# A change to a kernel

A Trainium2 kernel in raw Bass. Each change is traced through the code before it is run; then its result is given, and at the end why.

## The inputs

From the reference program:

~~~python
kernel_name = 'mk_prb_d1_jaxref_r4_3e92ba'
~~~

The reference program's inputs, by name, type and shape:

~~~text
L0_attn_u: float32 [16, 1024, 256]
L0_attn_in_proj_w: float32 [1156, 256]
L0_attn_conv_w: float32 [640, 4]
L0_attn_conv_b: float32 [640]
L0_attn_dt_bias: float32 [4]
L0_attn_A_log: float32 [4]
L0_attn_D: float32 [4]
L0_attn_x_norm_w: float32 [256]
L0_attn_x_norm_b: float32 [256]
L0_attn_rms_w: float32 [512]
L0_attn_out_proj_w: float32 [256, 512]
L0_ffn_w_gate: float32 [704, 256]
L0_ffn_w_up: float32 [704, 256]
L0_ffn_w_down: float32 [256, 704]
~~~

## The kernel

This version passes the check below. Parts that the changes do not touch are left out, as marked.

~~~python
from contextlib import ExitStack
import concourse.bass as bass
from concourse import mybir
F32 = mybir.dt.float32
U32 = mybir.dt.uint32
ALU = mybir.AluOpType
ACT = mybir.ActivationFunctionType
AX = mybir.AxisListType
P = 128
TILES = 4
BLOCK = P * TILES
HALVES = 2
TAPS = 4
# ... lines 14 to 19 left out
class Place:
    def __init__(self, seq, off):
        self.seq, self.off = seq, off
    def count(self, per, extra):
        return self.seq * (HALVES * per) + (self.off * per + extra)
    def plus(self, n):
        return Place(self.seq, self.off + n)
class Signal:
    def __init__(self, sem, per, unit=1):
        self.sem, self.per, self.unit = sem, per, unit
        self.credit = per * unit
    def at(self, place, n=None):
        n = self.per - 1 if n is None else n
        return self.sem, place.count(self.per * self.unit, (self.per + n + 1) * self.unit)
class Banks:
    def __init__(self, filled, setup, jobs):
        self.filled_sem = filled
        self.slot, self.per = {}, [0] * len(filled)
        self.order = [[name for name, b in jobs if b == bank] for bank in range(len(filled))]
        self.read_by = {}
# ... lines 40 to 53 stand in the diff
        b, i = self.slot[name]
        return self.filled_sem[b], place.count(self.per[b], self.before[b] + i + 1)
    def emptied(self, place, *name):
        b, i = self.slot[name]
        signal, ahead, n = self.read_by[self.order[b][i - 1]]
        return signal.at(place.plus(ahead - (i == 0)), n)
    def setup_filled(self, n):
        b, i = self.setup[n]
        return self.filled_sem[b], i + 1
def build(nc, u, in_proj_w, conv_w, conv_b, dt_bias, A_log, D_skip, x_norm_w, x_norm_b, rms_w,
          out_proj_w, w_gate, w_up, w_down, out):
    SEQS, LEN, DIM = u.shape
    INNER = out_proj_w.shape[1]
    HEADS = A_log.shape[0]
    FF = w_gate.shape[0]
    CONV = conv_w.shape[0]
    STATE = (CONV - INNER) // 2
    KT = DIM // P
    ZT = INNER // P
    XT = CONV // P
    assert LEN == HALVES * BLOCK and INNER == HEADS * P and HEADS == ZT and 2 * STATE == P
    MT = ZT + XT + 1
# ... lines 76 to 83 left out
    with ExitStack() as ctx:
# ... lines 85 to 94 left out
        after = sb("after", [P, P])
# ... lines 96 to 103 left out
        d_bc = sb("d_bc", [P, HEADS])
# ... lines 105 to 123 left out
        u2n = sb("u2n", [P, TILES, DIM])
# ... lines 125 to 128 left out
        u2t = sb("u2t", [P, KT, BLOCK])
        xqt = sb("xqt", [P, KT, BLOCK])
        dtr = sb("dtr", [P, TILES * HEADS])
        dtn = sb("dtn", [P, TILES * HEADS])
        dte = sb("dte", [P, TILES * HEADS])
        dtw = sb("dtw", [P, TILES * HEADS])
        dtl = sb("dtl", [P, TILES * HEADS])
# ... lines 136 to 142 left out
        zs = arena[:, 3 * part:3 * part + ZT * BLOCK].rearrange("p (m i) -> p m i", m=ZT)
        xraw = sb("xraw", [P, HALVES, XT, TAPS - 1 + BLOCK])
        xc = sb("xc", [P, XT, BLOCK])
        ct = sb("ct", [STATE, BLOCK])
        xd = sb("xd", [P, ZT, BLOCK])
# ... lines 148 to 152 left out
        state = sb("state", [STATE, 2, HEADS, P])
        kept = sb("kept", [STATE, HEADS, P])
        g = sb("g", [P, 2, HEADS, P])
        gsq = sb("gsq", [P, 2, HEADS, P])
# ... lines 157 to 159 left out
        hv = sb("hv", [P, 2, FF])
        he = sb("he", [P, 2, FF])
        hs = sb("hs", [P, 2, HB])
        hrs = sb("hrs", [P, 2, HB])
# ... lines 164 to 197 stand in the diff
        a_down = a_up + FT * DIM
        a_end = a_down + 2 * FF
        raw_in = arena[:, a_in:a_out].rearrange("p (m d) -> p m d", m=MT)
# ... lines 201 to 206 left out
        assert a_end <= 4 * part and max(a_end - a_gate, MT * DIM) <= HALVES * XT * (TAPS - 1 + BLOCK)
        moves = []
        for k in range(KT):
            for m0 in range(0, MT, 4):
                ms = range(m0, min(m0 + 4, MT))
                n = (min(m0 * P + 4 * P, DT0 + HEADS)) - m0 * P
                moves.append(([raw_in[:, m, k * P:(k + 1) * P] for m in ms], n, P,
                              win_t[:, k, m0 * P:m0 * P + n]))
            for raw, c0 in ((raw_gate, 0), (raw_up, FF)):
                for m0 in range(0, FT, 4):
                    ms = range(m0, min(m0 + 4, FT))
                    n = min(m0 * P + 4 * P, FF) - m0 * P
                    moves.append(([raw[:, m, k * P:(k + 1) * P] for m in ms], n, P,
                                  wgu_t[:, k, c0 + m0 * P:c0 + m0 * P + n]))
        for k0 in range(0, ZT, 2):
            moves.append(([raw_out[:, m, k * P:(k + 1) * P] for k in (k0, k0 + 1) for m in range(2)],
# ... lines 223 to 227 left out
        bank = Banks([sem(f"bank{b}_filled") for b in range(8)],
                     [n % 8 for n in range(len(moves) + 1)], jobs)
        def signal(name, per, unit=1):
            return Signal(sem(name), per, unit)
# ... lines 232 to 250 left out
        u2n_done = signal("u2n_done", 1)
# ... lines 252 to 259 left out
        minus_abs_done = signal("minus_abs_done", 1)
        one_plus_done = signal("one_plus_done", 1)
# ... lines 262 to 264 left out
        tap_done = signal("tap_done", XT * (TAPS - 1))
# ... lines 266 to 279 left out
        yd_done = signal("yd_done", TILES)
        g_done = signal("g_done", TILES)
        state_done = signal("state_done", TILES)
        xc_round = signal("xc_round", 1)
        u2t_done = signal("u2t_done", KT)
        xqt_done = signal("xqt_done", KT)
        dte_done = signal("dte_done", 1)
        dtl_done = signal("dtl_done", 1)
# ... lines 288 to 292 left out
        xc_done = signal("xc_done", XT)
        xd_done = signal("xd_done", ZT)
# ... lines 295 to 297 left out
        gsq_done = signal("gsq_done", TILES)
# ... lines 299 to 301 left out
        xq_done = signal("xq_done", 1)
# ... lines 303 to 311 left out
        bank.read_by = {("dt",): (dtr_done, 0, 0)}
# ... lines 313 to 336 left out
        def _(sp):
            for s in (loaded, stored, c_moved):
                sp.sem_inc(s.sem, s.credit)
# ... lines 340 to 349 left out
            def body(at, h, more):
                if more:
                    nxt = at.plus(1)
                    sp.wait_ge(*out_done.at(at.plus(-1)))
                    sp.sem_inc(waited, 1)
                    src = u_rows[at.seq, 1] if h == 0 else u_rows[at.seq + 1, 0]
                    sp.dma_start(u_in[:, (h + 1) % 2], src).then_inc(loaded.sem, 16)
                sp.wait_ge(*xc_done.at(at, 0))
                sp.sem_inc(waited, 1)
                sp.wait_ge(*ce_done.at(at.plus(-1)))
                sp.sem_inc(waited, 1)
                sp.wait_ge(*bank.filled(at.plus(-1), "score", TILES - 1))
                sp.dma_start(ct[:, :], xc[STATE:P, XT - 1, :]).then_inc(c_moved.sem, 16)
                sp.wait_ge(*out_done.at(at))
                sp.sem_inc(waited, 1)
                sp.dma_start(out_rows[at.seq, h], o_sb[:, h]).then_inc(stored.sem, 16)
            blocks(sp, body)
            sp.wait_ge(*stored.at(Place(SEQS - 1, 1)))
# ... lines 368 to 374 stand in the diff
                b, i = bank.setup[n]
                if n >= 8:
                    pe.wait_ge(moved[n % 2], (n - 8) // 2 + 1)
                for q, src in enumerate(srcs):
                    mm = nc.tensor.transpose(banks[b][0:rows, q * P:(q + 1) * P], src, ident[:, :])
                mm.then_inc(bank.filled_sem[b], 1)
            b, i = bank.setup[len(moves)]
# ... lines 382 to 384 left out
            nc.tensor.matmul(banks[b][:, 0:HEADS], ones[0:HEADS, :], diag4[:, :], start=True, stop=True).then_inc(bank.filled_sem[b], 1)
            pe.wait_ge(moved[0], (len(moves) + 1) // 2 + 1)
            def turn(at, name, source, ready):
                for k in range(KT):
                    pe.wait_ge(*ready.at(at))
                    pe.wait_ge(*bank.emptied(at.plus(-1), "next", name, k))
                    for t in range(TILES):
                        mm = nc.tensor.transpose(banks[bank.of("next", name, k)][:, t * P:(t + 1) * P],
                                                 source[:, t, k * P:(k + 1) * P], ident[:, :])
                    mm.then_inc(bank.filled_sem[bank.of("next", name, k)], 1)
            def in_proj(at, name, col, m):
                b = bank.of(name, m)
                pe.wait_ge(*bank.emptied(at, name, m))
                for k in range(KT):
                    mm = nc.tensor.matmul(banks[b][:, :], win_t[:, k, col:col + P], u2t[:, k, :],
                                          start=(k == 0), stop=(k == KT - 1))
                mm.then_inc(bank.filled_sem[b], 1)
            def ffn_up(at, t):
                for j in range(2):
                    for name, c0 in (("gate", j * FH), ("up", FF + j * FH)):
                        b = bank.of(name, t, j)
                        pe.wait_ge(*bank.emptied(at, name, t, j))
                        for k in range(KT):
                            mm = nc.tensor.matmul(banks[b][:, 0:FH], xqt[:, k, t * P:(t + 1) * P],
                                                  wgu_t[:, k, c0:c0 + FH], start=(k == 0), stop=(k == KT - 1))
                        mm.then_inc(bank.filled_sem[b], 1)
# ... lines 411 to 416 stand in the diff
                for t in range(TILES):
                    for k in range(KT):
                        mm = nc.tensor.matmul(banks[bank.of("dt")][:, t * HEADS:(t + 1) * HEADS],
                                              u2t[:, k, t * P:(t + 1) * P], win_t[:, k, DT0:DT0 + HEADS],
                                              start=(k == 0), stop=(k == KT - 1))
# ... lines 422 to 429 stand in the diff
                    b = bank.of("seg", t)
                    pe.wait_ge(*bank.emptied(at, "seg", t))
                    nc.tensor.matmul(banks[b][:, :], after[:, :], rows, start=True, stop=True).then_inc(bank.filled_sem[b], 1)
# ... lines 433 to 438 stand in the diff
                    cols = slice(t * P, (t + 1) * P)
                    b = bank.of("xtok", t)
                    pe.wait_ge(*xc_done.at(at))
                    pe.wait_ge(*bank.emptied(at, "xtok", t))
                    for m in range(ZT):
                        mm = nc.tensor.transpose(banks[b][:, m * P:(m + 1) * P], xc[:, m, cols], ident[:, :])
                    mm.then_inc(bank.filled_sem[b], 1)
                    b = bank.of("score", t)
                    pe.wait_ge(*c_moved.at(at))
                    pe.wait_ge(*bank.emptied(at, "score", t))
                    nc.tensor.transpose(banks[b][:, 0:P], xc[:, XT - 1, cols], ident[:, :])
                    nc.tensor.matmul(banks[b][:, P:2 * P], xc[0:STATE, XT - 1, cols], ct[:, cols],
                                     start=True, stop=True).then_inc(bank.filled_sem[b], 1)
                def scan_out(t):
# ... lines 453 to 466 left out
                    mm.then_inc(bank.filled_sem[b], 1)
                    b = bank.of("state", t)
                    pe.wait_ge(*bw_done.at(at, t))
                    pe.wait_ge(*bank.emptied(at, "state", t))
# ... lines 471 to 473 left out
                    mm.then_inc(bank.filled_sem[b], 1)
                def h_turn(t):
                    pe.wait_ge(*hq_done.at(at, t))
                    for part_, ks in ((0, range(0, 4)), (1, range(4, FT))):
                        b = bank.of("ht", t, part_)
                        pe.wait_ge(*bank.emptied(at, "ht", t, part_))
                        for q, k in enumerate(ks):
                            w = P if k < FT - 1 else FR
                            mm = nc.tensor.transpose(banks[b][0:w, q * P:(q + 1) * P],
                                                     hv[:, t % 2, k * P:k * P + w], ident[:, :])
                        mm.then_inc(bank.filled_sem[b], 1)
                def output(t):
                    b = bank.of("sumsq", t)
                    pe.wait_ge(*gsq_done.at(at, t))
                    pe.wait_ge(*bank.emptied(at, "sumsq", t))
                    for m in range(ZT):
                        mm = nc.tensor.matmul(banks[b][:, 0:1], gsq[:, t % 2, m], ones[:, 0:1],
                                              start=(m == 0), stop=(m == ZT - 1))
                    mm.then_inc(bank.filled_sem[b], 1)
                    b = bank.of("out", t)
                    pe.wait_ge(*bank.emptied(at, "out", t))
                    for m in range(ZT):
                        nc.tensor.matmul(banks[b][:, 0:DIM], g[:, t % 2, m], wout_t[:, m, :],
                                         start=(m == 0), stop=(m == ZT - 1))
                    pe.wait_ge(*ht_done.at(at, 2 * t + 1))
                    for k in range(FT):
                        w = P if k < FT - 1 else FR
# ... lines 501 to 518 stand in the diff
        def _(act):
            for s in (xc_round, u2t_done, xqt_done, dte_done, dtl_done, xraw_done, tap3_done, decay_done, carry_done, zs_done,
                      xc_done, xd_done, sg_done, hc_done, ht_done, gsq_done):
                act.sem_inc(s.sem, s.credit)
            for dst, src in ((xw_bc, x_norm_w), (xb_bc, x_norm_b), (rw_bc, rms_w), (d_bc, D_skip), (a_bc, A_log)):
# ... lines 524 to 529 left out
            act.activation(a_bc[:, :], a_bc[:, :], ACT.Exp).then_inc(a_exp, 1)
            for n, (srcs, width, rows, dst) in enumerate(moves):
                if n % 2:
                    act.wait_ge(*bank.setup_filled(n))
                    act.activation(dst, banks[bank.setup[n][0]][0:rows, 0:width], ACT.Copy).then_inc(moved[1], 1)
            def turned(at, name, dst, done, guard):
                for k in range(KT):
                    b = bank.of("next", name, k)
                    act.wait_ge(*bank.filled(at.plus(-1), "next", name, k))
                    if guard is not None:
                        act.wait_ge(*guard)
                    act.activation(dst[:, k, :], banks[b][:, :], ACT.Copy).then_inc(done.sem, 1)
            def x_round(at):
                act.wait_ge(*xe_done.at(at))
                act.activation(xe[:, :], xe[:, :], ACT.Relu, bias=round_bias[:, 0:1], scale=ROUND).then_inc(xc_round.sem, 1)
            def gates(at, t):
                for j in range(2):
                    b = bank.of("gate", t, j)
                    act.wait_ge(*bank.filled(at, "gate", t, j))
                    act.wait_ge(*(h_done.at(at, 2 * t - 2 + j) if t else h_done.at(at.plus(-1), 2 * TILES - 2 + j)))
                    act.activation(sg[:, j * FH:(j + 1) * FH], banks[b][:, 0:FH], ACT.Silu).then_inc(sg_done.sem, 1)
            act.wait_ge(consts_done, 4)
            x_round(start)
            turned(start, "u", u2t, u2t_done, None)
            turned(start, "q", xqt, xqt_done, None)
            def h_round(at, t):
# ... lines 556 to 565 stand in the diff
                    act.activation(xraw[:, 1, :, 0:TAPS - 1], xraw[:, 0, :, BLOCK:], ACT.Copy).then_inc(halo_done, 1)
                for n, m in enumerate(x_order):
                    b = bank.of("x", m)
                    act.wait_ge(*bank.filled(at, "x", m))
                    if n == 0:
                        act.wait_ge(*tap_done.at(at.plus(-1)))
                        act.wait_ge(*bank.filled(at.plus(-1), "score", TILES - 1))
                        act.wait_ge(*c_moved.at(at.plus(-1)))
                        act.wait_ge(*xd_done.at(at.plus(-1)))
                    act.activation(xraw[:, h, m, TAPS - 1:], banks[b][:, :], ACT.Identity,
# ... lines 576 to 581 stand in the diff
                    if t == 0:
                        act.wait_ge(*att_done.at(at.plus(-1)))
                        act.wait_ge(*bw_done.at(at.plus(-1)))
                        act.wait_ge(*ce_done.at(at.plus(-1)))
                        act.wait_ge(*kept_done.at(at.plus(-1)))
                    act.activation(decay[:, t].rearrange("p h i -> p (h i)"), banks[b][:, :], ACT.Exp).then_inc(decay_done.sem, 1)
# ... lines 588 to 614 stand in the diff
                        if t < 2:
                            act.wait_ge(*bank.filled(at.plus(-1), "out", TILES - 2 + t))
                        else:
                            act.wait_ge(*bank.filled(at, "out", t - 2))
                        c0 = (k0 - 4 * part_) * P
                        ins = act.activation(ht[0:rows, t % 2, k0:k1].rearrange("p k i -> p (k i)"),
                                             banks[b][0:rows, c0:c0 + (k1 - k0) * P], ACT.Copy)
                        if k1 != FT - 1:
# ... lines 623 to 638 stand in the diff
            for s in (rstd1_done, rstd2_done, xv_done, xq_done, da_done, da_upto_done, att_done, ce_done,
                      kept_done, hq_done, hv_done, rg_done):
                pool.sem_inc(s.sem, s.credit)
            pool.memset(raw_in[:, MT - 1], 0.0)
# ... lines 643 to 660 left out
            def roots(at):
                pool.wait_ge(*mv_done.at(at))
                pool.tensor_tensor(rstd1[:, :], ve[:, :], minus_half[:, 0:TILES], ALU.pow).then_inc(rstd1_done.sem, 1)
                pool.wait_ge(*var2_done.at(at))
                pool.tensor_tensor(rstd2[:, :], ve2[:, :], minus_half[:, 0:TILES], ALU.pow).then_inc(rstd2_done.sem, 1)
            def spread(x, n):
                return x.unsqueeze(2).broadcast_to((P, n, FP4))
            def x_over_scale(at):
                pool.wait_ge(*xscale_done.at(at))
                pool.wait_ge(*bank.filled(at.plus(-2), "next", "q", KT - 1))
                pool.tensor_tensor(xv[:, :].rearrange("p (b e) -> p b e", e=FP4),
                                   xn[:, :, :].rearrange("p t (b e) -> p (t b) e", e=FP4),
                                   spread(xrs[:, :], TILES * WB), ALU.mult).then_inc(xv_done.sem, 1)
            def x_times_scale(at):
                pool.wait_ge(*xround_done.at(at))
                v = xv[:, :].rearrange("p (b e) -> p b e", e=FP4)
                pool.tensor_tensor(v, v, spread(xs[:, :], TILES * WB), ALU.mult).then_inc(xq_done.sem, 1)
# ... lines 678 to 687 left out
            def h_times_scale(at, t):
                pool.wait_ge(*hround_done.at(at, t))
                v = hv[:, t % 2].rearrange("p (b e) -> p b e", e=FP4)
                pool.tensor_tensor(v, v, spread(hs[:, t % 2], HB), ALU.mult).then_inc(hq_done.sem, 1)
            def rms_root(at, t):
                pool.wait_ge(*rq_done.at(at, t))
                pool.tensor_tensor(rg[:, t % 2:t % 2 + 1], rq[:, t % 2:t % 2 + 1], minus_half[:, 0:1],
                                   ALU.pow).then_inc(rg_done.sem, 1)
            def body(at, h, more):
# ... lines 697 to 699 left out
                pool.wait_ge(*da_done.at(at))
                for t in range(TILES):
                    if t == 0:
# ... lines 703 to 709 stand in the diff
                    if t < 2:
                        pool.wait_ge(*bank.filled(at.plus(-1), "state", TILES - 2 + t))
                    else:
                        pool.wait_ge(*bank.filled(at, "state", t - 2))
                    pool.tensor_tensor(att[:, t % 2], decay[:, t], scm[:, t % 2].unsqueeze(1).broadcast_to((P, HEADS, P)),
                                       ALU.mult).then_inc(att_done.sem, 1)
                    pool.wait_ge(*carry_done.at(at, t))
                    pool.wait_ge(*c_moved.at(at))
# ... lines 718 to 723 stand in the diff
                                           carry[:, t, :, P - 1:P].broadcast_to((STATE, HEADS, P)),
# ... lines 725 to 743 stand in the diff
        def _(dve):
            for s in (stats_done, mv_done, var2_done, rstd12_done, xn_done, u2n_done, xamax_done, xs_done, xrs_done,
                      xscale_done, xe_done, xt_done, xround_done, dtr_done, minus_abs_done, one_plus_done, lost_done, dt_rest_done, dt_done, tap_done, h_done, hamax_done, hs_done, hrs_done,
                      hscale_done, he_done, htm_done, hround_done, xdt_done, scm_done, bw_done, rq_done, mix_done,
                      out_done, yd_done, g_done, state_done):
                dve.sem_inc(s.sem, s.credit)
# ... lines 750 to 774 left out
            dve.sem_inc(raw_ready, 1)
# ... lines 776 to 785 left out
            dve.sem_inc(raw_ready, 1)
            link(dve.tensor_tensor(raw_out, raw_out, nsq[:, MT:MT + 2].unsqueeze(2).broadcast_to((P, 2, INNER)), ALU.mult))
            link(dve.tensor_tensor(raw_out, raw_out, rw_bc[:, :].unsqueeze(1).broadcast_to((P, 2, INNER)), ALU.mult))
            dve.sem_inc(raw_ready, 1)
# ... lines 790 to 796 left out
            dve.sem_inc(raw_ready, 1)
            dve.wait_ge(a_exp, 1)
            link(dve.tensor_scalar(a_bc[:, :], a_bc[:, :], -1.0, None, ALU.mult))
            for n, (srcs, width, rows, dst) in enumerate(moves):
                if n % 2 == 0:
                    dve.wait_ge(*bank.setup_filled(n))
                    dve.tensor_copy(dst, banks[bank.setup[n][0]][0:rows, 0:width]).then_inc(moved[0], 1)
# ... lines 804 to 806 left out
            def norm_stats(at, h):
                dve.wait_ge(*loaded.at(at))
                for t in range(TILES):
                    dve.bn_stats(stats[:, t], u_in[:, h, t]).then_inc(stats_done.sem, 1)
                dve.wait_ge(*stats_done.at(at))
                dve.sem_inc(waited, 1)
                for t in range(TILES):
                    mm = dve.bn_aggr(mv[:, t], stats[:, t])
                mm.then_inc(rstd12_done.sem, 1)
                dve.wait_ge(*rstd12_done.at(at, 0))
                dve.tensor_scalar(ve[:, :], mv[:, :, 1], EPS, None, ALU.add).then_inc(mv_done.sem, 1)
            def norm_second(at):
                dve.wait_ge(*rstd1_done.at(at))
                dve.tensor_tensor(ve2[:, :], mv[:, :, 1], rstd1[:, :], ALU.mult).then_inc(xt_done.sem, 1)
                dve.wait_ge(*xt_done.at(at, 0))
                dve.tensor_tensor(ve2[:, :], ve2[:, :], rstd1[:, :], ALU.mult).then_inc(xt_done.sem, 1)
                dve.wait_ge(*xt_done.at(at, 1))
                dve.tensor_scalar(ve2[:, :], ve2[:, :], EPS, None, ALU.add).then_inc(var2_done.sem, 1)
            def norm_apply(at, h):
                dve.wait_ge(*xv_done.at(at.plus(-1)))
                for t in range(TILES):
                    ins = dve.tensor_scalar(xn[:, t], u_in[:, h, t], mv[:, t, 0:1], rstd1[:, t:t + 1], ALU.subtract, ALU.mult)
                ins.then_inc(xn_done.sem, 1)
                dve.wait_ge(*rstd2_done.at(at))
                dve.wait_ge(*xn_done.at(at))
                for t in range(TILES):
                    if t == 0 and h is not None:
                        pass
                    ins = dve.tensor_scalar(u2n[:, t], xn[:, t], rstd2[:, t:t + 1], None, ALU.mult)
                ins.then_inc(u2n_done.sem, 1)
            def x_scales(at):
                dve.tensor_reduce(xs[:, :], xn[:, :, :].rearrange("p t (b e) -> p (t b) e", e=FP4), AX.X, ALU.max,
                                  apply_absolute_value=True).then_inc(xamax_done.sem, 1)
                dve.wait_ge(*xamax_done.at(at))
                dve.tensor_scalar(xs[:, :], xs[:, :], SIXTH, 1e-12, ALU.mult, ALU.max).then_inc(xs_done.sem, 1)
                dve.wait_ge(*xs_done.at(at))
                dve.reciprocal(xrs[:, :], xs[:, :]).then_inc(xrs_done.sem, 1)
                dve.wait_ge(*xrs_done.at(at))
                dve.tensor_scalar(xrs[:, :], xrs[:, :], JUST_BELOW, None, ALU.mult).then_inc(xscale_done.sem, 1)
            def x_exponent(at):
                dve.wait_ge(*xv_done.at(at))
                dve.tensor_scalar(xe[:, :].bitcast(U32), xv[:, :].bitcast(U32), EXPONENT, None,
                                  ALU.bitwise_and).then_inc(xe_done.sem, 1)
# ... lines 850 to 862 left out
            def h_make(at, t):
                for j in range(2):
                    b = bank.of("up", t, j)
                    dve.wait_ge(*bank.filled(at, "up", t, j))
                    dve.wait_ge(*sg_done.at(at, 2 * t + j))
                    if j == 0:
                        if t < 2:
                            dve.wait_ge(*bank.filled(at.plus(-1), "ht", TILES - 2 + t, 1))
                        else:
                            dve.wait_ge(*bank.filled(at, "ht", t - 2, 1))
# ... lines 873 to 883 left out
            def h_exponent(at, t):
                dve.wait_ge(*hv_done.at(at, t))
                dve.tensor_scalar(he[:, t % 2].bitcast(U32), hv[:, t % 2].bitcast(U32), EXPONENT, None,
                                  ALU.bitwise_and).then_inc(he_done.sem, 1)
            def h_to_grid(at, t):
                dve.wait_ge(*hc_done.at(at, t))
                dve.scalar_tensor_tensor(out=hv[:, t % 2], in0=he[:, t % 2], scalar=ROUND, in1=hv[:, t % 2], op0=ALU.add,
                                         op1=ALU.add).then_inc(htm_done.sem, 1)
                dve.wait_ge(*htm_done.at(at, t))
                dve.scalar_tensor_tensor(out=hv[:, t % 2], in0=he[:, t % 2], scalar=ROUND, in1=hv[:, t % 2], op0=ALU.add,
                                         op1=ALU.subtract, reverse1=True).then_inc(hround_done.sem, 1)
            def body(at, h, more):
                nxt = at.plus(1)
                dve.wait_ge(*bank.filled(at, "dt"))
# ... lines 898 to 901 left out
                dve.scalar_tensor_tensor(out=dtn[:, :], in0=dtr[:, :], scalar=-1.0, in1=dtr[:, :], op0=ALU.mult,
                                         op1=ALU.min).then_inc(minus_abs_done.sem, 1)
                dve.wait_ge(*dte_done.at(at))
                dve.tensor_scalar(dtw[:, :], dte[:, :], 1.0, None, ALU.add).then_inc(one_plus_done.sem, 1)
                dve.wait_ge(*one_plus_done.at(at))
                dve.scalar_tensor_tensor(out=dtn[:, :], in0=dtw[:, :], scalar=-1.0, in1=dte[:, :], op0=ALU.add,
                                         op1=ALU.subtract).then_inc(lost_done.sem, 1)
                dve.wait_ge(*lost_done.at(at))
                dve.scalar_tensor_tensor(out=dtr[:, :], in0=dtr[:, :], scalar=0.0, in1=dtn[:, :], op0=ALU.max,
                                         op1=ALU.subtract).then_inc(dt_rest_done.sem, 1)
                dve.wait_ge(*dt_rest_done.at(at))
                dve.wait_ge(*dtl_done.at(at))
                dve.wait_ge(*da_done.at(at.plus(-1)))
                dve.tensor_tensor(dts[:, :, :].rearrange("p t h -> p (t h)"), dtr[:, :], dtl[:, :], ALU.add).then_inc(dt_done.sem, 1)
                if h:
                    dve.wait_ge(halo_done, at.seq + 1)
                for n, m in enumerate(x_order):
                    dve.wait_ge(*xraw_done.at(at, n))
                    dve.wait_ge(*tap3_done.at(at, n))
                    for j in range(TAPS - 1):
# ... lines 922 to 930 stand in the diff
                        dve.wait_ge(*bank.filled(at.plus(-1), "state", TILES - 2 + t))
                    else:
                        dve.wait_ge(*bank.filled(at, "state", t - 2))
                    dve.tensor_tensor(xdt[:, t % 2], banks[b][:, :].rearrange("p (h i) -> p h i", h=HEADS),
                                      dts[:, t].unsqueeze(2).broadcast_to((P, HEADS, P)), ALU.mult).then_inc(xdt_done.sem, 1)
                    b2 = bank.of("score", t)
                    dve.wait_ge(*bank.filled(at, "score", t))
                    dve.tensor_tensor(scm[:, t % 2], banks[b2][:, P:2 * P], upto[:, :], ALU.mult).then_inc(scm_done.sem, 1)
# ... lines 939 to 963 stand in the diff
                    dve.wait_ge(*zs_done.at(at))
                    if t < 2:
                        dve.wait_ge(*bank.filled(at.plus(-1), "out", TILES - 2 + t))
                        dve.wait_ge(*gsq_done.at(at.plus(-1), TILES - 2 + t))
                    else:
                        dve.wait_ge(*bank.filled(at, "out", t - 2))
                        dve.wait_ge(*gsq_done.at(at, t - 2))
                    dve.tensor_tensor(g[:, t % 2], banks[b][:, :].rearrange("p (h i) -> p h i", h=HEADS),
# ... lines 972 to 977 stand in the diff
                    dve.wait_ge(*kept_done.at(at, t))
                    if h == 0 and t == 0:
# ... lines 980 to 985 stand in the diff
                b = bank.of("sumsq", t)
                dve.wait_ge(*bank.filled(at, "sumsq", t))
                dve.tensor_scalar(rq[:, t % 2:t % 2 + 1], banks[b][:, 0:1], 1.0 / INNER, EPS, ALU.mult,
                                  ALU.add).then_inc(rq_done.sem, 1)
            def output(at, h, t):
                b = bank.of("out", t)
                dve.wait_ge(*bank.filled(at, "out", t))
                dve.wait_ge(*rg_done.at(at, t))
                if t == 0:
                    dve.wait_ge(*stored.at(at.plus(-1)))
                dve.scalar_tensor_tensor(out=o_sb[:, h, t], in0=banks[b][:, 0:DIM], scalar=rg[:, t % 2:t % 2 + 1],
                                         in1=u_in[:, h, t], op0=ALU.mult, op1=ALU.add).then_inc(mix_done.sem, 1)
                dve.wait_ge(*mix_done.at(at, t))
                dve.tensor_tensor(o_sb[:, h, t], o_sb[:, h, t], banks[b][:, DIM:2 * DIM], ALU.add).then_inc(out_done.sem, 1)
# ... lines 1000 to 1002 left out
def kernel(**inputs):
# ... lines 1004 to 1009 left out
    for name in _NAMES:
        a = _np.ascontiguousarray(inputs[name])
        arrays[f"in_{name}"] = a
        args.append(nc.dram_tensor(f"in_{name}", a.shape, _mybir.dt.from_np(a.dtype), kind="ExternalInput").ap())
    shape = inputs["L0_attn_u"].shape
    args.append(nc.dram_tensor("out_0", shape, _mybir.dt.from_np(_np.dtype("float32")), kind="ExternalOutput").ap())
# ... lines 1016 to 1018 left out
~~~

## The check

Each version is built for the chip and then run in the instruction-level simulator with its race detector on. The run must end, and the outputs must be finite and agree with the reference within bounds. A version can fail by a data race, a semaphore race, a deadlock, NaN or inf, wrong values, a read of memory that it has not written, or a refusal by the build. The simulator fills memory that was never written with NaN and refuses most reads of bytes that still belong to an earlier tile. The race detector takes semaphore waits and drains, with what follows from them, as order. Queue order serves between TensorE's matmuls and transposes, except in the row-tile case below; on another engine it does not order a compute instruction's write after an earlier compute instruction's read, whatever the distance. It also counts as data races, when nothing orders them, two engines on one PSUM bank and 32-partition quadrant, reads included; two matmuls from different row tiles of one tiling mode into one bank and quadrant; and two Pool instructions in which different Q7 cores both read or both write the same 16 partitions, the cores being counted from each operand's start partition. A wait on an engine's compute instruction covers its earlier compute instructions. Most reads of SBUF or PSUM bytes last written under another tensor's name are refused, padding included.

## Change 1, to the kernel above

~~~diff
--- before.py
+++ after.py
@@ -40,14 +40,17 @@
         for name, bank in jobs:
             self.slot[name] = (bank, self.per[bank])
             self.per[bank] += 1
-        ahead = [name for name, _ in jobs if name[0] == "next"]
-        self.before = list(self.per)
+        self.lead, self.rest = list(self.per), [0] * len(filled)
+        for name, b in jobs:
+            if name[0] == "next":
+                self.lead[b] = self.slot[name][1]
+                self.rest[b] = self.per[b] - self.lead[b] - 1
+        ran = [0] * len(filled)
         self.setup = []
-        for bank in setup:
-            self.setup.append((bank, self.before[bank]))
-            self.before[bank] += 1
-        for name in ahead:
-            self.before[self.slot[name][0]] += 1
+        for b in setup:
+            self.setup.append((b, self.lead[b] + ran[b]))
+            ran[b] += 1
+        self.before = [per + n for per, n in zip(self.per, ran)]
     def of(self, *name):
         return self.slot[name][0]
     def filled(self, place, *name):
@@ -164,34 +167,46 @@
         ht = sb("ht", [P, 2, FT, P])
         o_sb = sb("o_sb", [P, 2, TILES, DIM])
         banks = [ctx.enter_context(nc.psum_tensor(f"bank{b}", [P, 512], F32)) for b in range(8)]
-        jobs, wide = [], [0]
-        def w_job(*name):
-            jobs.append((name, wide[0] % 2))
-            wide[0] += 1
-        w_job("dt")
+        jobs = []
+        def job(*name):
+            jobs.append((name, len(jobs) % 8))
+        def ffn_jobs(t):
+            for j in range(2):
+                job("gate", t, j)
+                job("up", t, j)
+        job("dt")
         x_order = [XT - 1] + list(range(ZT))
         for m in x_order:
-            w_job("x", m)
+            job("x", m)
         for t in range(TILES):
-            w_job("seg", t)
-            w_job("cum", t)
+            job("seg", t)
+            job("cum", t)
+        ffn_jobs(0)
         for m in range(ZT):
-            w_job("z", m)
-        for k in range(KT):
-            w_job("next", "u", k)
-        for k in range(KT):
-            w_job("next", "q", k)
+            job("z", m)
+        job("xtok", 0)
+        job("score", 0)
         for t in range(TILES):
-            for j in range(2):
-                jobs.append((("gate", t, j), 2 + 2 * j))
-                jobs.append((("up", t, j), 3 + 2 * j))
-        for t in range(TILES + 1):
-            if t < TILES:
-                jobs += [(("xtok", t), 6), (("score", t), 7)]
+            if t < TILES - 1:
+                ffn_jobs(t + 1)
+            if t == TILES - 2:
+                for k in range(KT):
+                    job("next", "u", k)
+            if t == TILES - 1:
+                for k in range(KT):
+                    job("next", "q", k)
+            job("ht", t, 0)
+            job("ht", t, 1)
+            if t < TILES - 1:
+                job("xtok", t + 1)
+                job("score", t + 1)
+            job("y", t)
+            job("state", t)
             if t:
-                jobs += [(("sumsq", t - 1), 6), (("out", t - 1), 7)]
-            if t < TILES:
-                jobs += [(("ht", t, 0), 6), (("ht", t, 1), 7), (("y", t), 6), (("state", t), 7)]
+                job("sumsq", t - 1)
+                job("out", t - 1)
+        job("sumsq", TILES - 1)
+        job("out", TILES - 1)
         a_in, a_out = 0, MT * DIM
         a_gate = a_out + 2 * INNER
         a_up = a_gate + FT * DIM
@@ -368,7 +383,7 @@
         @blk.tensor
         def _(pe):
             for b in range(8):
-                pe.sem_inc(bank.filled_sem[b], bank.per[b])
+                pe.sem_inc(bank.filled_sem[b], bank.lead[b])
             pe.wait_ge(consts_done, 4)
             pe.wait_ge(raw_ready, 3)
             for n, (srcs, width, rows, dst) in enumerate(moves):
@@ -411,6 +426,9 @@
             xv3 = xv[:, :].rearrange("p (t d) -> p t d", t=TILES)
             turn(start, "u", u2n, u2n_done)
             turn(start, "q", xv3, xq_done)
+            for b in range(8):
+                if bank.rest[b]:
+                    pe.sem_inc(bank.filled_sem[b], bank.rest[b])
             def body(at, h, more):
                 pe.wait_ge(*u2t_done.at(at))
                 pe.wait_ge(*bank.emptied(at, "dt"))
@@ -422,8 +440,6 @@
                 mm.then_inc(bank.filled_sem[bank.of("dt")], 1)
                 for m in x_order:
                     in_proj(at, "x", (ZT + m) * P, m)
-                pe.wait_ge(*xqt_done.at(at))
-                ffn_up(at, 0)
                 for t in range(TILES):
                     pe.wait_ge(*da_upto_done.at(at, t))
                     rows = da_upto[:, t].rearrange("p h i -> p (h i)")
@@ -433,6 +449,8 @@
                     b = bank.of("cum", t)
                     pe.wait_ge(*bank.emptied(at, "cum", t))
                     nc.tensor.matmul(banks[b][0:STATE, :], ones[:, 0:STATE], rows, start=True, stop=True).then_inc(bank.filled_sem[b], 1)
+                pe.wait_ge(*xqt_done.at(at))
+                ffn_up(at, 0)
                 for m in range(ZT):
                     in_proj(at, "z", m * P, m)
                 def scan_in(t):
@@ -501,18 +519,20 @@
                         mm = nc.tensor.matmul(banks[b][:, DIM:2 * DIM], ht[0:w, t % 2, k, :], wdown_t[0:w, k, :],
                                               start=(k == 0), stop=(k == FT - 1))
                     mm.then_inc(bank.filled_sem[b], 1)
-                for t in range(TILES):
-                    scan_in(t)
+                scan_in(0)
+                for t in range(TILES):
                     if t < TILES - 1:
                         ffn_up(at, t + 1)
+                    if t == TILES - 2 and more:
+                        turn(at.plus(1), "u", u2n, u2n_done)
+                    if t == TILES - 1 and more:
+                        turn(at.plus(1), "q", xv3, xq_done)
+                    h_turn(t)
+                    if t < TILES - 1:
+                        scan_in(t + 1)
+                    scan_out(t)
                     if t:
                         output(t - 1)
-                    h_turn(t)
-                    scan_out(t)
-                    if t == 2 and more:
-                        turn(at.plus(1), "u", u2n, u2n_done)
-                if more:
-                    turn(at.plus(1), "q", xv3, xq_done)
                 output(TILES - 1)
             blocks(pe, body)
         @blk.scalar
@@ -556,10 +576,6 @@
                 act.wait_ge(*he_done.at(at, t))
                 act.activation(he[:, t % 2], he[:, t % 2], ACT.Relu, bias=round_bias[:, 0:1], scale=ROUND).then_inc(hc_done.sem, 1)
             def body(at, h, more):
-                act.wait_ge(*minus_abs_done.at(at))
-                act.activation(dte[:, :], dtn[:, :], ACT.Exp).then_inc(dte_done.sem, 1)
-                act.wait_ge(*one_plus_done.at(at))
-                act.activation(dtl[:, :], dtw[:, :], ACT.Ln).then_inc(dtl_done.sem, 1)
                 if h:
                     act.wait_ge(*xraw_done.at(at.plus(-1)))
                     act.wait_ge(*tap_done.at(at.plus(-1)))
@@ -576,6 +592,12 @@
                                    bias=bias[:, ZT + m:ZT + m + 1]).then_inc(xraw_done.sem, 1)
                     act.activation(xc[:, m, :], banks[b][:, :], ACT.Identity, bias=bias_tap[:, m:m + 1],
                                    scale=cw[:, m, TAPS - 1:TAPS]).then_inc(tap3_done.sem, 1)
+                    if n == 0:
+                        act.wait_ge(*minus_abs_done.at(at))
+                        act.activation(dte[:, :], dtn[:, :], ACT.Exp).then_inc(dte_done.sem, 1)
+                    if n == 1:
+                        act.wait_ge(*one_plus_done.at(at))
+                        act.activation(dtl[:, :], dtw[:, :], ACT.Ln).then_inc(dtl_done.sem, 1)
                 for t in range(TILES):
                     b = bank.of("seg", t)
                     act.wait_ge(*bank.filled(at, "seg", t))
@@ -588,27 +610,39 @@
                     b = bank.of("cum", t)
                     act.wait_ge(*bank.filled(at, "cum", t))
                     act.activation(carry[:, t].rearrange("p h i -> p (h i)"), banks[b][0:STATE, :], ACT.Exp).then_inc(carry_done.sem, 1)
+                for n, m in enumerate(x_order):
+                    act.wait_ge(*tap_done.at(at, (TAPS - 1) * (n + 1) - 1))
+                    act.activation(xc[:, m, :], xc[:, m, :], ACT.Silu).then_inc(xc_done.sem, 1)
+                gates(at, 0)
+                for m in range(ZT):
+                    if m == 0:
+                        act.wait_ge(*yd_done.at(at.plus(-1)))
+                    act.wait_ge(*xc_done.at(at, m + 1))
+                    act.activation(xd[:, m, :], xc[:, m, :], ACT.Copy, scale=d_bc[:, m:m + 1]).then_inc(xd_done.sem, 1)
                 for m in range(ZT):
                     b = bank.of("z", m)
                     act.wait_ge(*bank.filled(at, "z", m))
                     if m == 0:
                         act.wait_ge(*g_done.at(at.plus(-1)))
                     act.activation(zs[:, m, :], banks[b][:, :], ACT.Silu, bias=bias[:, m:m + 1]).then_inc(zs_done.sem, 1)
-                gates(at, 0)
-                for n, m in enumerate(x_order):
-                    act.wait_ge(*tap_done.at(at, (TAPS - 1) * (n + 1) - 1))
-                    act.activation(xc[:, m, :], xc[:, m, :], ACT.Silu).then_inc(xc_done.sem, 1)
-                for m in range(ZT):
-                    if m == 0:
-                        act.wait_ge(*yd_done.at(at.plus(-1)))
-                    act.wait_ge(*xc_done.at(at, m + 1))
-                    act.activation(xd[:, m, :], xc[:, m, :], ACT.Copy, scale=d_bc[:, m:m + 1]).then_inc(xd_done.sem, 1)
-                h_round(at, 0)
+                    if m == 1:
+                        h_round(at, 0)
+                def square(t):
+                    act.wait_ge(*g_done.at(at, t))
+                    if t < 2:
+                        act.wait_ge(*bank.filled(at.plus(-1), "sumsq", TILES - 2 + t))
+                    else:
+                        act.wait_ge(*bank.filled(at, "sumsq", t - 2))
+                    act.activation(gsq[:, t % 2], g[:, t % 2], ACT.Square).then_inc(gsq_done.sem, 1)
                 for t in range(TILES):
                     if t < TILES - 1:
                         gates(at, t + 1)
-                    if t == 1 and more:
+                    if t == 0 and more:
                         x_round(at.plus(1))
+                    if t == TILES - 2 and more:
+                        turned(at.plus(1), "u", u2t, u2t_done, bank.filled(at, "z", ZT - 1))
+                    if t == TILES - 1 and more:
+                        turned(at.plus(1), "q", xqt, xqt_done, bank.filled(at, "up", TILES - 1, 1))
                     for part_, k0, k1, rows in ((0, 0, 4, P), (1, 4, FT - 1, P), (1, FT - 1, FT, FR)):
                         b = bank.of("ht", t, part_)
                         act.wait_ge(*bank.filled(at, "ht", t, part_))
@@ -623,16 +657,7 @@
                             ins.then_inc(ht_done.sem, 1)
                     if t < TILES - 1:
                         h_round(at, t + 1)
-                    act.wait_ge(*g_done.at(at, t))
-                    if t < 2:
-                        act.wait_ge(*bank.filled(at.plus(-1), "sumsq", TILES - 2 + t))
-                    else:
-                        act.wait_ge(*bank.filled(at, "sumsq", t - 2))
-                    act.activation(gsq[:, t % 2], g[:, t % 2], ACT.Square).then_inc(gsq_done.sem, 1)
-                    if t == 2 and more:
-                        turned(at.plus(1), "u", u2t, u2t_done, bank.filled(at, "z", ZT - 1))
-                if more:
-                    turned(at.plus(1), "q", xqt, xqt_done, bank.filled(at, "up", TILES - 1, 1))
+                    square(t)
             blocks(act, body)
         @blk.gpsimd
         def _(pool):
@@ -703,7 +728,12 @@
                         pool.wait_ge(*bank.filled(at.plus(-1), "cum", TILES - 1))
                     pool.tensor_tensor(da_upto[:, t], upto[:, :].unsqueeze(1).broadcast_to((P, HEADS, P)),
                                        da[:, t].unsqueeze(2).broadcast_to((P, HEADS, P)), ALU.mult).then_inc(da_upto_done.sem, 1)
+                if more:
+                    roots(at.plus(1))
                 h_over_scale(at, 0)
+                if more:
+                    x_over_scale(at.plus(1))
+                h_times_scale(at, 0)
                 for t in range(TILES):
                     pool.wait_ge(*scm_done.at(at, t))
                     pool.wait_ge(*decay_done.at(at, t))
@@ -718,6 +748,8 @@
                     pool.tensor_tensor(ce[:, t % 2], carry[:, t],
                                        ct[:, t * P:(t + 1) * P].unsqueeze(1).broadcast_to((STATE, HEADS, P)),
                                        ALU.mult).then_inc(ce_done.sem, 1)
+                    if t:
+                        h_times_scale(at, t)
                     if h or t:
                         pool.wait_ge(*state_done.at(*((at, t - 1) if t else (at.plus(-1), TILES - 1))))
                         pool.tensor_tensor(kept[:, :, :], state[:, t % 2],
@@ -725,19 +757,13 @@
                                            ALU.mult).then_inc(kept_done.sem, 1)
                     else:
                         pool.sem_inc(kept_done.sem, 1)
-                    h_times_scale(at, t)
                     if t < TILES - 1:
                         h_over_scale(at, t + 1)
-                    if t:
-                        rms_root(at, t - 1)
-                    if more and t == 0:
-                        roots(at.plus(1))
-                    if more and t == 1:
-                        pass
-                    if more and t == 0:
-                        x_over_scale(at.plus(1))
-                    if more and t == 2:
+                    if t == 1 and more:
                         x_times_scale(at.plus(1))
+                    if t > 1:
+                        rms_root(at, t - 2)
+                rms_root(at, TILES - 2)
                 rms_root(at, TILES - 1)
             blocks(pool, body)
         @blk.vector
@@ -922,9 +948,18 @@
                         dve.scalar_tensor_tensor(out=xc[:, m, :], in0=xraw[:, h, m, j:j + BLOCK], scalar=cw[:, m, j:j + 1],
                                                  in1=xc[:, m, :], op0=ALU.mult, op1=ALU.add).then_inc(tap_done.sem, 1)
                         dve.wait_ge(*tap_done.at(at, (TAPS - 1) * n + j))
+                if more:
+                    norm_stats(nxt, (h + 1) % 2)
+                    norm_second(nxt)
+                    dve.wait_ge(*bank.filled(at.plus(-1), "next", "u", KT - 1))
+                    norm_apply(nxt, (h + 1) % 2)
+                    x_scales(nxt)
                 h_make(at, 0)
                 h_exponent(at, 0)
-                for t in range(TILES):
+                if more:
+                    x_exponent(nxt)
+                h_to_grid(at, 0)
+                def scan_operands(t):
                     b = bank.of("xtok", t)
                     dve.wait_ge(*bank.filled(at, "xtok", t))
                     if t < 2:
@@ -939,25 +974,14 @@
                     dve.wait_ge(*decay_done.at(at, t))
                     dve.tensor_tensor(bw[:, t % 2], banks[b2][:, 0:STATE].unsqueeze(1).broadcast_to((P, HEADS, STATE)),
                                       decay[:, t, :, P - 1:P].broadcast_to((P, HEADS, STATE)), ALU.mult).then_inc(bw_done.sem, 1)
-                    h_to_grid(at, t)
+                scan_operands(0)
+                for t in range(TILES):
                     if t < TILES - 1:
                         h_make(at, t + 1)
-                    if t:
-                        self_rms(dve, at, t - 1)
-                    if more and t == 0:
-                        norm_stats(nxt, (h + 1) % 2)
-                        norm_second(nxt)
-                        dve.wait_ge(*bank.filled(at.plus(-1), "next", "u", KT - 1))
-                        norm_apply(nxt, (h + 1) % 2)
-                        x_scales(nxt)
-                    if more and t == 1:
-                        x_exponent(nxt)
-                    if more and t == 2:
+                        h_exponent(at, t + 1)
+                        scan_operands(t + 1)
+                    if t == 0 and more:
                         x_to_grid(nxt)
-                    if t < TILES - 1:
-                        h_exponent(at, t + 1)
-                    if t:
-                        output(at, h, t - 1)
                     b = bank.of("y", t)
                     dve.wait_ge(*bank.filled(at, "y", t))
                     dve.wait_ge(*xd_done.at(at))
@@ -972,6 +996,8 @@
                                       xd[:, :, t * P:(t + 1) * P], ALU.add).then_inc(yd_done.sem, 1)
                     dve.wait_ge(*yd_done.at(at, t))
                     dve.tensor_tensor(g[:, t % 2], g[:, t % 2], zs[:, :, t * P:(t + 1) * P], ALU.mult).then_inc(g_done.sem, 1)
+                    if t < TILES - 1:
+                        h_to_grid(at, t + 1)
                     b = bank.of("state", t)
                     dve.wait_ge(*bank.filled(at, "state", t))
                     psum = banks[b][0:STATE, :].rearrange("p (h i) -> p h i", h=HEADS)
@@ -980,6 +1006,9 @@
                         dve.tensor_copy(state[:, (t + 1) % 2], psum).then_inc(state_done.sem, 1)
                     else:
                         dve.tensor_tensor(state[:, (t + 1) % 2], psum, kept[:, :, :], ALU.add).then_inc(state_done.sem, 1)
+                    if t:
+                        self_rms(dve, at, t - 1)
+                        output(at, h, t - 1)
                 self_rms(dve, at, TILES - 1)
                 output(at, h, TILES - 1)
             def self_rms(dve, at, t):
~~~

### Trace

1. Hunks in order.
   - `Banks.__init__`: new `lead`, `rest`, `setup` indices and `before`.
   - Job list: one round robin over 8 banks instead of fixed groups.
   - PE start: `sem_inc` by `lead[b]` instead of `per[b]`, then by `rest[b]` after the two start turns.
   - PE body: `ffn_up(at, 0)` after seg/cum. The loop becomes ffn, turn, h_turn, scan_in(t+1), scan_out, output(t-1).
   - ACT: dte/dtl inside the x loop, Silu of xc before z, h_round(0) inside z, `square`, and turns at t = 2 and 3.
   - Pool: roots and x_over_scale before the loop; h_times_scale, x_times_scale and rms_root moved.
   - DVE: next-block norms before `h_make(at, 0)`, `scan_operands` one tile ahead, h_to_grid after g, self_rms/output at the end of each trip.
   - No shape, SBUF buffer or DRAM tensor is new.

2. Sizes. `banks[b][:, m*P:(m+1)*P]` for m < ZT in 512 columns, `[P, 512]` filled from all HEADS, and `for m in range(2)` over raw_out fit HEADS = ZT = 4, DIM = 256, KT = 2. From `2 * STATE == P`, XT = 5.

3. Job numbers, bank = number mod 8.
   - dt 0; x 1-5; seg/cum 6-13; ffn0 14-17; z 18-21; xtok0 22, score0 23.
   - t=0: ffn1 24-27, ht 28-29, xtok1/score1 30-31, y0 32, state0 33.
   - t=1: ffn2 34-37, ht 38-39, xtok2/score2 40-41, y1 42, state1 43, sumsq0 44, out0 45.
   - t=2: ffn3 46-49, next u 50-51, ht 52-53, xtok3/score3 54-55, y2 56, state2 57, sumsq1 58, out1 59.
   - t=3: next q 60-61, ht 62-63, y3 64, state3 65, sumsq2 66, out2 67. Then sumsq3 68, out3 69.

   Total 70: banks 0-5 have per = 9, banks 6-7 have 8. Does PE issue in this order? dt, x, seg/cum, `ffn_up(at, 0)`, z, `scan_in(0)`, then the loop body line by line: yes, as long as `more` is true.

4. Start counts. Bank 2 holds 2, 10, 18, 26, 34, 42, 50, 58, 66; u0 is index 6, so lead = 6 and rest = 2. Bank 4 has q0 (60) at index 7, so lead = 7 and rest = 1. Is the setup wait right? `self.setup.append((b, self.lead[b] + ran[b]))` with a wait for i + 1 gives lead + 1 for the first move, as incremented. ACT's first wait for u0 is `filled(start.plus(-1), ...)` = -9 + (9 + ran) + 6 + 1 = ran + 7, equal to lead 6 + ran moves + 1. After `rest` the value is ran + 9 = `before`. The arithmetic closes.

5. Can the `rest` increment meet the wait meant for the transpose? `pe.sem_inc(bank.filled_sem[b], bank.rest[b])` follows `turn(start, "q", ...)` with no wait on the transposes' completion. For bank 5, ACT waits for ran + 8; the value is ran + 7, and both the transpose of q1 and the rest of 1 can raise it. The Trainium skill's PSUM page says that an increment on a sequencer instruction fires when earlier instructions are dispatched, not completed. So this is a possible semaphore race. Whether the checker treats this `sem_inc` as behind the transposes in PE's queue is not settled by the printed lines.

6. Do the counts survive a block with `more` false? In the old list the next jobs came last in banks 0 and 1, so nothing of the same block followed them in a bank. Now sumsq1 (58) and sumsq2 (66) follow u0 in bank 2, out1 (59) and out2 (67) follow u1 in bank 3, and sumsq3/out3 follow q0/q1 in banks 4 and 5. `blocks` is left out, but SP's `u_rows[at.seq + 1, 0]` under `if more` for h = 1 means the last block must have `more` false.

7. Last block on PE. `if t == TILES - 2 and more:` skips turn u, and no line increments bank 2's semaphore in its place. At t = 2 `output(1)` runs `pe.wait_ge(*bank.emptied(at, "sumsq", 1))`. Here b = 2, i = 7, `self.order[b][i - 1]` = ("next", "u", 0). Its `read_by` line is left out. Old `dt`, at i = 0 behind next q, needed `ahead - 1` to mean this block's xqt, so ahead is 1 if the entry keeps that sense. The wait is then `u2t_done.at(at.plus(1), 0)`. With NB blocks, that is 2·NB + 2 + 1 = 2·NB + 3. The increments are credit 2, start 2, and 2 for each of NB - 1 turns: 2·NB + 2. It is one short, and PE stops for ever.

8. Does the finding depend on that unseen entry? Take the fill counts instead. In the last block bank 2 gets at most 8 of its 9 fills. DVE's `dve.wait_ge(*bank.filled(at, "sumsq", 2))` asks for before + i + 1 = before + 9 beyond the earlier blocks. The last value is before + 8 even if PE passes every wait. So DVE stops in `self_rms(dve, at, 2)` at the latest, out_done never finishes, and SP waits for `out_done.at(at)`. It hangs either way.

9. Remaining cross-engine order in a middle block. DVE needs `x_to_grid(nxt)` at t = 0 after ACT's `x_round` at t = 0, which follows `gates(at, 1)`; `sg` there waits for h_done of tile 0, already made by DVE. Pool's x_times_scale at t = 1 comes before the q turn at t = 3. DVE at t = 1 waits for nothing from `output(1)` before PE issues it. No cycle shows there.

10. ACT's dte after the first x: `minus_abs_done` comes from DVE's dt work, which waits only for the dt fill and earlier signals. DVE then waits for dte_done, which ACT gives after x n = 0 and before needing taps of this block. This closes.

11. Ranking. The missing fills of the last block stall on every schedule: sumsq and out jobs now sit behind next jobs that the last block never runs. The `rest` increment is an earlier but less certain hazard, depending on how the detector orders PE's own increments. The forecast is a deadlock in the last block, with a semaphore race as the alternative.

Verdict before the run: it deadlocks (chance of passing: 3 in 100).

### Result

The version failed with a semaphore race.

~~~text
SemaphoreRace: PE (I-271) increments semaphore 102:bank2_filled from 10 to 12 and is not ordered after Activation (I-1824)'s wait for it >= 10, which can be met by PE (I-252) (incremented it to 10) and also by this update: on hardware the wait may pass after either.
~~~

## Trying a fix

Step 5 found this race: PE (I-271) adds `rest`, 10 to 12, unordered after transpose fill I-252, which Activation (I-1824) awaits. PE must await those fills. Steps 6 to 8's missing last-block counts and a Pool/DVE cycle at `rms_root`, contrary to step 9, need mending too.

~~~diff
--- before.py
+++ after.py
@@ -429,4 +429,5 @@
             for b in range(8):
                 if bank.rest[b]:
+                    pe.wait_ge(bank.filled_sem[b], bank.before[b] - bank.rest[b])
                     pe.sem_inc(bank.filled_sem[b], bank.rest[b])
             def body(at, h, more):
@@ -528,4 +529,9 @@
                     if t == TILES - 1 and more:
                         turn(at.plus(1), "q", xv3, xq_done)
+                    if t >= TILES - 2 and not more:
+                        name = "u" if t == TILES - 2 else "q"
+                        for k in range(KT):
+                            pe.wait_ge(*bank.emptied(at, "next", name, k))
+                            pe.sem_inc(bank.filled_sem[bank.of("next", name, k)], 1)
                     h_turn(t)
                     if t < TILES - 1:
@@ -644,4 +650,7 @@
                     if t == TILES - 1 and more:
                         turned(at.plus(1), "q", xqt, xqt_done, bank.filled(at, "up", TILES - 1, 1))
+                    if t >= TILES - 2 and not more:
+                        s = u2t_done if t == TILES - 2 else xqt_done
+                        act.sem_inc(s.sem, s.credit)
                     for part_, k0, k1, rows in ((0, 0, 4, P), (1, 4, FT - 1, P), (1, FT - 1, FT, FR)):
                         b = bank.of("ht", t, part_)
@@ -758,10 +767,10 @@
                     else:
                         pool.sem_inc(kept_done.sem, 1)
+                    if t > 1:
+                        rms_root(at, t - 2)
                     if t < TILES - 1:
                         h_over_scale(at, t + 1)
                     if t == 1 and more:
                         x_times_scale(at.plus(1))
-                    if t > 1:
-                        rms_root(at, t - 2)
                 rms_root(at, TILES - 2)
                 rms_root(at, TILES - 1)
~~~

Bank 2 waits for 12 - 2 = 10 before `rest`. The last block supplies PE and ACT counts, after the banks' previous readers. `rms_root(at, 0)` now precedes `h_over_scale(at, 3)`: DVE's `output(at, h, 0)` needs the root before it reaches `h_make(at, 3)`. The left-out `read_by` table and `blocks` remain risks, as does a further buffer race in the new order; the recounted waits otherwise close, so a pass is likelier than not. Chance of passing: 75 in 100.

The patched version failed with a data race.

~~~text
PsumBankConflict: PSUM bank conflict (core 0): PE WRITE(bank4) and the earlier Activation READ(bank4) both use PSUM bank 4, partitions 0-31, and nothing orders them: the earlier instruction is Activation instruction #24 and engine PE is only synchronized with Activation instructions through #23. Two engines may not access one 2048-byte PSUM bank within the same 32-partition quadrant at the same time, reads included and whether or not their bytes overlap (here partitions 0-127 on Activation and 0-127 on PE): the bank is one single-ported RAM per partition and the hardware does not arbitrate. On trn2 the NEFF runs to completion and NRT reports TRAINIUM_NC_ERROR_TYPE_PSUM_COLLISION (NRT_EXEC_COMPLETED_WITH_ERR, code 1004), a colliding read can return corrupted data and a colliding Activation or DVE write is mostly dropped; measured for every pairing of a PE write, an Activation read or write and a DVE read or write in one block, clean across quadrants and across banks. Order the two with a semaphore wait, or put them on different banks. (neuron-cc's scheduler fences such pairs, in a pas
~~~

### A second try, on top of the first

The `rest` race is gone; a PSUM conflict that it hid now shows. PE writes bank 4 unordered after Activation instruction #24's read; PE knows only through #23. The message ends cut. Activation reads bank 4 at the start only in `turned(start, "q", ...)`, k = 0. The first block's job there is number 4, an x job. Its `emptied` names the previous `sumsq` of tile 3, which a start credit satisfies, and PE has awaited only `u2t_done`; `xqt_done` comes later, before `ffn_up(at, 0)`. The old `dt` guard likely awaited `xqt_done`, so the new job list exposed this. Bank 5, job 5 after q1, has the same gap; banks 2 and 3 are covered by `u2t_done`. PE must await both start copies once, before the blocks; later blocks need no added wait.

~~~diff
--- before.py
+++ after.py
@@ -431,4 +431,5 @@
                     pe.wait_ge(bank.filled_sem[b], bank.before[b] - bank.rest[b])
                     pe.sem_inc(bank.filled_sem[b], bank.rest[b])
+            pe.wait_ge(*xqt_done.at(start))
             def body(at, h, more):
                 pe.wait_ge(*u2t_done.at(at))
~~~

The wait counts the credit of 2 plus both start copies, so banks 4 and 5 are read before the first x jobs. ACT's copies need only the start fills, which PE has already issued, so no cycle arises. The wait also covers ACT's setup reads. Later blocks reach banks 4 and 5 through `sumsq` and `out` of tile 3, issued behind the q copies. A further race in the reordered loop may still hide. Chance of passing: 80 in 100.

The patched version passed the check.

The run confirms the fill counts and the order of the first block's writes to banks 4 and 5; the patched version was not run on a chip. The patch cures both reported faults and keeps the round robin. "PE must await those fills" is too strong: a wait ordering `rest` after ACT's wait would also do. The second cause guesses at the old `dt` guard. The last-block counts and the `rms_root` move were never tested alone. "PE must await both start copies once, before the blocks" is too strong as well: an order after them ahead of the first x jobs on banks 4 and 5 would do, and the wait as placed also holds back `dt` and the x jobs before them in the first block.

## Why change 1 failed

The rule that decides the first message: an increment that a wait did not count is safe when ordered after that wait or after the increments it counted. The bare `rest` was ordered after neither. Before the change no such increment existed: all of `per[b]` came ahead of every fill.

The second fault has its own rule: a start credit satisfies a wait but orders nothing after reads made during start-up. `emptied` names only the previous job of the steady cycle, so where a bank's start copy is covered only by that job's credit, another wait must order the first write after the copy. Before the change the next jobs stood last in banks 0 and 1, so the guard of the first job there named such a copy.

A chip is exposed to the first fault too. The Trainium skill's PSUM page says that semaphore ops run on the sequencer, which waits for dispatch only. In bank 5 the `rest` of 1 comes right after the q1 transpose and could release ACT before it lands (not run).

The trace in hindsight. Step 5 had the right lines and asked the right question, whether the `sem_inc` comes behind the transposes, but left it open. The page it cites, that dispatch is not completion, answers it for the chip, and the check takes waits and drains, with what follows from them, as order: no PE wait or drain from `turn(start, "u", u2n, u2n_done)` to the loop supplies that order. Step 11 then called the race "less certain" and ranked it below the last-block hang, though it is met during start-up.

Steps 6 to 8 recount correctly if `more` is false in the last block. Likely a real further fault, though no run showed it alone; the patched version supplies the missing counts.

Step 9 looked for a cycle and missed one that the printed waits point to; the body of `h_over_scale` is left out. At t = 1 DVE's `output(at, h, 0)` waits for `rg_done`. Pool gave it at t = 2, behind `h_over_scale(at, 3)`, which likely needs DVE's later `h_make(at, 3)`. No run reached this before it was mended.

No step followed the start copies into the first block, where banks 4 and 5 were written behind a credit alone. The first try missed that as well.

To carry over. When a change adds a bare `sem_inc` to top up a counter in mid-stream, list the other engines' waits that do not count it, and check for each that the increment is ordered after the wait or after the increments which the wait counts. Standing behind an engine instruction in the queue does not order a bare `sem_inc` after that instruction's completion. When jobs change banks, check also that the first write to each bank is ordered after its start-up reader, directly or through other waits, since a credit gives no such order.
